# A change to a kernel

A Trainium2 kernel in raw Bass. Each change is traced through the code before it is run; then its result is given, and at the end why.

## The inputs

From the reference program:

~~~python
kernel_name = 'mk_decoder_postln_d1_seqx_r4_3c7790'
~~~

The reference program's inputs, by name, type and shape:

~~~text
x: float32 [4, 1024, 256]
ctx_768: float32 [4, 77, 192]
mask_BxS_bk0: bool [4, 1024]
L0_attn_Wqkv: float32 [768, 256]
L0_attn_Wout: float32 [256, 256]
L0_attn_Wpos: float32 [16, 4]
L0_attn_coeffs: float32 [4, 101]
L0_xattn_Wq: float32 [256, 256]
L0_xattn_Wkv: float32 [512, 192]
L0_ffn_Wg: float32 [8, 256]
L0_ffn_W1: float32 [8, 512, 256]
L0_ffn_b1: float32 [8, 512]
L0_ffn_A1: float32 [8, 16, 256]
L0_ffn_B1: float32 [8, 512, 16]
L0_ffn_W2: float32 [8, 256, 512]
L0_ffn_b2: float32 [8, 256]
L0_ffn_A2: float32 [8, 16, 512]
L0_ffn_B2: float32 [8, 256, 16]
L0_ffn_W3: float32 [8, 512, 256]
L0_ffn_b3: float32 [8, 512]
L0_ffn_A3: float32 [8, 16, 256]
L0_ffn_B3: float32 [8, 512, 16]
~~~

## The kernel

This version passes the check below. Parts that the changes do not touch are left out, as marked.

~~~python
import math
from contextlib import ExitStack
import numpy as np
import concourse.bass as bass
from concourse import mybir
F32 = mybir.dt.float32
BF16 = mybir.dt.bfloat16
I32 = mybir.dt.int32
U8 = mybir.dt.uint8
ALU = mybir.AluOpType
ACT = mybir.ActivationFunctionType
AXX = mybir.AxisListType.X
RMAX = bass.bass_isa.ReduceOp.max
P = 128
B, S, D = 4, 1024, 256
# ... lines 16 to 25 left out
NCH = T // CH
# ... lines 27 to 80 left out
def attention_space(nc, ctx):
    def sb(name, shape, dt=F32):
        return ctx.enter_context(nc.sbuf_tensor("sa_" + name, shape, dt))
    def sem(name):
        return ctx.enter_context(nc.semaphore("sa_" + name))
# ... lines 86 to 90 left out
    return {
# ... lines 92 to 105 left out
        "ps_o": [ctx.enter_context(nc.psum_tensor(f"sa_o{i}", [P, CH], F32)) for i in range(2)],
# ... lines 107 to 117 left out
def front(nc, io, cc, cs, sa, block):
    with ExitStack() as ctx:
        def sb(name, shape, dt=F32):
            return ctx.enter_context(nc.sbuf_tensor("qp_" + name, shape, dt))
        def sem(name):
            return ctx.enter_context(nc.semaphore("qp_" + name))
# ... lines 124 to 161 left out
        use = {name: j for j, name in enumerate(SPARE)}
# ... lines 163 to 208 left out
        def _(pe):
            def fill(name):
# ... lines 211 to 245 left out
                elif kind == "top":
                    pe.wait_ge(set_up, 2)
                    last = nc.tensor.matmul(out[0:1, 0:P], cs["top"][:, 0:1], cc["ident"][:, :], start=True, stop=True)
                elif kind == "early_top":
                    pe.wait_ge(bound_done, 1)
                    last = nc.tensor.matmul(out[0:1, 0:64], k_early[0:64, 0:1], cc["ident"][0:64, 0:64], start=True, stop=True)
# ... lines 252 to 290 left out
            def key_bound():
# ... lines 292 to 294 left out
                nc.tensor.matmul(ps_u[0][0:1, 0:64], k_top[0:64, 0:1], cc["ident"][0:64, 0:64], start=True, stop=True
# ... lines 296 to 374 left out
        def _(dve):
# ... lines 376 to 386 left out
            def drain(name):
                kind, k, bank = name.rstrip("0123"), int(name[-1]) if name[-1].isdigit() else 0, spare(name)
                dve.wait_ge(spare_filled, use[name] + 1)
                if kind == "mix":
                    last = nc.vector.tensor_copy(combined[:, :], bank[:TAPS, :H])
                elif kind == "table":
                    nc.vector.tensor_copy(table[:, :], bank[:RES, 0:H])
                    last = nc.vector.reduce_max(peak[:, :], bank[:H, P:P + RES], AXX)
                elif kind == "line":
                    dve.wait_ge(spare_drained, use["table"] + 1)
                    last = nc.vector.tensor_scalar(line[:, k * 512:(k + 1) * 512], bank[:H, :], peak[:, 0:1], 4.0,
                                                   ALU.subtract, ALU.mult)
                elif kind == "keys":
                    last = nc.vector.tensor_copy(cs["k_rows"][:, k, :], bank[:, 0:B * NK])
                elif kind == "gram":
                    last = nc.vector.tensor_tensor(cs["gram"][:, k, :], bank[:, 0:P], cs["same16"][:, :], ALU.mult)
                elif kind == "values":
                    dve.wait_ge(set_up, 1)
                    for b in (2 * k, 2 * k + 1):
                        last = nc.vector.tensor_copy(
                            cc["v_all"][:, b, :].rearrange("p (h e) -> p h e", e=32)[:, :, 0:HD],
                            bank[:NK, b % 2 * D:(b % 2 + 1) * D].rearrange("p (h e) -> p h e", e=HD))
                elif kind == "image":
                    dve.wait_ge(spare_drained, use[f"keys{k}"] + 1)
                    last = nc.vector.tensor_tensor(cs["product"][:, k, :], bank[:, 0:B * NK], cs["k_rows"][:, k, :], ALU.mult)
                elif kind == "norm":
                    last = nc.vector.reduce_max(cs["norms"][:, k:k + 1], bank[:, 0:B * NK], AXX)
                elif kind == "top":
                    last = nc.vector.reduce_max(cs["top"][0:1, 1:2], bank[0:1, 0:P], AXX)
                elif kind == "early_top":
                    last = nc.vector.reduce_max(k_early[0:1, 1:2], bank[0:1, 0:64], AXX)
                elif kind == "early_shift":
                    last = nc.vector.tensor_copy(k_early[:, 2:3], bank[:, 0:1])
                else:
                    last = nc.vector.tensor_copy(cs["top"][:, 2:3], bank[:, 0:1])
# ... lines 422 to 518 left out
def self_attention(nc, io, cc, sa, block):
    with ExitStack() as ctx:
        def sb(name, shape, dt=F32):
            return ctx.enter_context(nc.sbuf_tensor("sa_" + name, shape, dt))
        def sem(name):
            return ctx.enter_context(nc.semaphore("sa_" + name))
# ... lines 525 to 717 left out
def cross_constants(nc, ctx):
    arena = ctx.enter_context(nc.sbuf_tensor("arena", [P, ARENA], F32))
    space = CrossSpace(arena)
    cc = {
        "arena": arena,
        "ident": space.take(P, P), "ones": space.take(P, P),
# ... lines 724 to 728 left out
        "flag": ctx.enter_context(nc.sbuf_tensor("flag", [P, 1], I32)),
        "w_loaded": ctx.enter_context(nc.semaphore("cross_w_loaded")),
        "den_loaded": ctx.enter_context(nc.semaphore("den_loaded")),
        "rec_done": ctx.enter_context(nc.semaphore("rec_done")),
        "rec_stored": ctx.enter_context(nc.semaphore("rec_stored")),
        "oc0_loaded": ctx.enter_context(nc.semaphore("oc0_loaded")),
        "x10_loaded": ctx.enter_context(nc.semaphore("x10_loaded")),
    }
    return cc
def cross_setup_space(nc, ctx):
    def sb(name, shape, dt=F32):
        return ctx.enter_context(nc.sbuf_tensor("cs_" + name, shape, dt))
# ... lines 741 to 750 left out
def load_cross_constants(act, io, cc, cs):
    for dst, name in ((cs["ctx_a"], "ctxT_a"), (cs["ctx_b"], "ctxT_b"), (cs["wkv_a"], "wkvT_a"),
                      (cs["wkv_b"], "wkvT_b"), (cs["parity"], "parity"), (cs["same16"], "same16"),
                      (cs["mask8"], "mask"), (cc["ident"], "ident"),
# ... lines 755 to 771 left out
def moments_of(dve, nc, stats_done, stats_count, stats, moments, halves_done, before, done):
    gap = moments[:, :, 2]
    spread = moments[:, :, 3]
# ... lines 775 to 778 left out
    nc.vector.scalar_tensor_tensor(out=spread, in0=gap, scalar=0.25, in1=gap, op0=ALU.mult,
# ... lines 780 to 782 left out
    nc.vector.scalar_tensor_tensor(out=moments[:, :, 1], in0=moments[:, :, 1], scalar=1.0 / D, in1=spread,
# ... lines 784 to 788 left out
def misc_uses():
    order = [("project", 0, 0), ("project", 0, 1), ("x1T", 0, 0), ("x1T", 0, 1), ("q", 0, 0), ("q", 0, 1)]
    for n in range(NCH):
        after, before = n >= 1, n + 1 < NCH
        order += [("project", n + 1, 0)] if before else []
        order += [("project", n + 1, 1)] if before else []
        order += [("rank", n - 2, 0)] if n >= 2 else []
# ... lines 796 to 800 left out
    order += [("rank", NCH - 2, 0), ("x2T", NCH - 1, 0), ("x2T", NCH - 1, 1), ("gate", NCH - 1, 0), ("gateT", NCH - 1, 0),
              ("verdict", NCH, 0),
              ("rank", NCH - 1, 0)]
# ... lines 804 to 808 left out
def w2_pairs():
    return [(q, i, m) for q, i in ((1, 0), (0, 0), (0, 1), (1, 1)) for m in range(2)]
def routing_space(nc, ctx):
    def sb(name, shape, dt=F32):
        return ctx.enter_context(nc.sbuf_tensor("ro_" + name, shape, dt))
    return {
# ... lines 815 to 823 left out
        "best": sb("best", [P, TT]), "spread": sb("spread", [P, TT, RANKS]), "place": sb("place", [P, TT * 2]),
# ... lines 825 to 840 left out
        step(nc.vector.scalar_tensor_tensor(out=key[:, :, :], in0=equal[:, :, :], scalar=1.0 / 16,
                                            in1=ro["order"][:, :].unsqueeze(1).to_broadcast([P, TT, E_]),
                                            op0=ALU.add, op1=ALU.mult))
        code = ro["x2_all"][:, t, D + 2] if n == 0 else best[:, :]
        step(nc.vector.tensor_reduce(code, key[:, :, :], AXX, ALU.max))
        last = nc.vector.tensor_tensor(hot[:, t, n, :], key[:, :, :], code.unsqueeze(2).to_broadcast([P, TT, E_]),
                                       ALU.is_equal)
# ... lines 848 to 856 left out
    step(nc.vector.tensor_tensor(ro["before"][:, c + 1, :], ro["before"][:, c, :], ro["tally"][:, :], ALU.add))
# ... lines 858 to 868 left out
def rank(nc, ro, ps, c):
    t = slice(c * TT, (c + 1) * TT)
    nc.tensor.matmul(ps[:, 0:TT * RANKS], ro["tri"][:, :], ro["hot"][:, t, :, :].rearrange("p t n e -> p (t n e)"),
                     start=True, stop=False)
    for ahead in range(1, TT):
        nc.tensor.matmul(ps[:, ahead * RANKS:TT * RANKS], ro["ones"][:, :],
                         ro["hot"][:, c * TT:(c + 1) * TT - ahead, :, :].rearrange("p t n e -> p (t n e)"),
                         start=False, stop=False)
    return nc.tensor.matmul(ps[:, 0:TT * RANKS].rearrange("p (t m) -> p t m", m=RANKS), ro["ones"][:, :],
                            ro["before"][:, c, :].unsqueeze(1).to_broadcast([P, TT, RANKS]), start=False, stop=True)
def count(nc, ro, ps):
    last_at = (TT + NCH - 1) * RANKS
    nc.tensor.matmul(ps[:, TT * RANKS:last_at], ro["ones"][:, :], ro["before"][:, 1:, :].rearrange("p c m -> p (c m)"),
                     start=True, stop=True)
    total = ps[:, last_at:last_at + RANKS]
    nc.tensor.matmul(total, ro["ones"][:, :], ro["before"][:, NCH - 1, :], start=True, stop=False)
    for tile in range(NTT - TT, NTT):
        last = nc.tensor.matmul(total, ro["ones"][:, :], ro["hot"][:, tile, :, :].rearrange("p n e -> p (n e)"),
                                start=False, stop=(tile == NTT - 1))
    return last
# ... lines 889 to 893 left out
def find_places(nc, step, ro, c):
    t = slice(c * TT, (c + 1) * TT)
    spread, place = ro["spread"], ro["place"]
    for n in range(2):
        last = nc.vector.tensor_tensor(spread[:, :, n * E_:(n + 1) * E_], ro["joint"][:, :, :], ro["hot"][:, t, n, :], ALU.mult)
    step(last)
    step(nc.vector.tensor_reduce(place[:, :], spread[:, :, :].rearrange("p t (n e) -> p (t n) e", e=E_), AXX, ALU.add))
    return nc.vector.tensor_copy(ro["place_u"][:, t, :].rearrange("p t n -> p (t n)"), place[:, :])
def tabulate(nc, release, step, spread, known, ident, ro, ps, scratch):
    space, groups = CrossSpace(scratch), NCH * E_
# ... lines 904 to 906 left out
    both, tiles, earlier, fresh = (space.take(P, NCH, E_) for _ in range(4))
# ... lines 908 to 915 left out
    release(nc.vector.tensor_copy(counts.rearrange("p c n e -> p (c n e)"), ps[:, TT * RANKS:(TT + NCH) * RANKS]))
# ... lines 917 to 940 left out
    step(nc.vector.scalar_tensor_tensor(out=hot, in0=flat(end), scalar=lane, in1=begun, op0=ALU.is_gt, op1=ALU.mult))
# ... lines 942 to 944 left out
    table = spread(nc.vector.tensor_tensor(diagonal, picked[0:NT, :].unsqueeze(2).to_broadcast([NT, TABLES, NT]),
                                           ident[0:NT, 0:NT].unsqueeze(1).to_broadcast([NT, TABLES, NT]), ALU.mult))
    known(nc.vector.tensor_copy(ro["tile_expert"][:, :], table[0:1, 2, :]))
# ... lines 948 to 952 left out
def diagonal_of(scratch):
    space = CrossSpace(scratch)
# ... lines 955 to 967 left out
def cross_block(nc, io, cc, sa, ro, x2_all, big, stage, block):
    with ExitStack() as ctx:
        def sb(name, shape, dt=F32):
            return ctx.enter_context(nc.sbuf_tensor("cb_" + name, shape, dt))
        def sem(name):
            return ctx.enter_context(nc.semaphore("cb_" + name))
        wout, wq, wg, ident, ones, mask = (cc[n] for n in ("wout", "wq", "wg", "ident", "ones", "mask"))
# ... lines 975 to 987 left out
        f2, scratch = late.take(P, 2, 3 * D), late.take(P, 6 * D)
# ... lines 989 to 1000 left out
        ps_att = [ctx.enter_context(nc.psum_tensor(f"cb_att{i}", [P, 512], F32)) for i in range(2)]
        def low_bank(u, r):
            return ps_att[r][:, :] if u % 3 == 2 else ps_l[u % 3][:, r, :]
        misc = misc_uses()
        OH, OTOK, ATT = 0, HG, HG + TT
        misc_filled, att_filled = sem("misc_filled"), sem("att_filled")
# ... lines 1007 to 1020 left out
        def bank(kind, n, part):
            return ps_misc[misc[kind, n, part] % 2]
        def wait_bank(eng, kind, n, part):
            use = misc[kind, n, part]
            if use >= 2:
                eng.wait_ge(misc_drained[use % 2], use // 2)
        def wait_filled(eng, kind, n, part):
            eng.wait_ge(misc_filled, misc[kind, n, part] + 1)
        def wait_drained(eng, kind, n, part):
            use = misc[kind, n, part]
            eng.wait_ge(misc_drained[use % 2], use // 2 + 1)
        def drained(kind, n, part):
            return misc_drained[misc[kind, n, part] % 2]
        @block.sync
        def _(sp):
# ... lines 1036 to 1062 left out
            def load_w2(n):
                q, i, _ = w2_pairs()[2 * n]
# ... lines 1065 to 1081 left out
        def _(pe):
            def project(n, half):
# ... lines 1084 to 1086 left out
                out = bank("project", n, half)
# ... lines 1088 to 1092 left out
                last.then_inc(misc_filled, 1)
            def turn_x1(n):
                pe.wait_ge(masked, TT * (n + 1))
                for k in range(KT):
                    wait_bank(pe, "x1T", n, k)
                    for t in range(TT):
                        last = nc.tensor.transpose(bank("x1T", n, k)[:, t * P:(t + 1) * P],
                                                   x1m[:, t, k * P:(k + 1) * P], ident[:, :])
                    last.then_inc(misc_filled, 1)
            def queries(n):
                for k in range(KT):
                    wait_drained(pe, "x1T", n, k)
                for m in range(KT):
                    wait_bank(pe, "q", n, m)
                    for k in range(KT):
                        last = nc.tensor.matmul(bank("q", n, m)[:, :], wq[:, k, m * P:(m + 1) * P], xT[:, k, :],
                                                start=(k == 0), stop=(k == KT - 1))
                    last.then_inc(misc_filled, 1)
            def logits_of(n, j):
                k, a, i = pair_heads(j)
                use, b = 2 * LOW + PAIRS * n + j, n // 2
                if j % 4 == 0:
                    wait_drained(pe, "q", n, k)
                if n == 0 and j == 0:
                    pe.wait_ge(exp_done, LOW_A)
                    pe.wait_ge(low_copied, LOW_V)
                else:
                    pe.wait_ge(exp_done, LOW_A + PAIRS * n + j - 1)
                for h in range(2):
                    rows = slice(32 * (2 * i + h), 32 * (2 * i + h) + 32)
                    last = nc.tensor.matmul(ps_l[use % 2][:NK, h, :], k_pad[rows, k, a, b * NK:(b + 1) * NK],
                                            qT[rows, k, :], start=True, stop=True)
                last.then_inc(l_filled, 1)
            def outputs(n, g):
                b, use = n // 2, OH + g
                if n + use // 2 >= 1:
                    pe.wait_ge(att_drained[use % 2], n * (ATT // 2) + use // 2)
                pe.wait_ge(exp_done, LOW_A + PAIRS * n + 4 * (g // 2) + 2 + g % 2 + 1)
                slot = HPG * ((HG * n + g) % GROUPS)
                for h in range(HPG):
                    head = HPG * g + h
                    last = nc.tensor.matmul(ps_att[use % 2][32 * h:32 * h + 32, :], v_all[:, b, head * 32:head * 32 + 32],
                                            pT[:, slot + h, :], start=True, stop=True)
                last.then_inc(att_filled, 1)
            def turn_outputs(n, tiles):
                for i in range(2):
                    pe.wait_ge(att_drained[i], n * (ATT // 2) + HG // 2)
                for s in tiles:
                    use = OTOK + s
                    pe.wait_ge(att_drained[use % 2], n * (ATT // 2) + use // 2)
                    for g in range(HG):
                        last = nc.tensor.transpose(ps_att[use % 2][:, g * P:(g + 1) * P], oT[:, g, s * P:(s + 1) * P],
                                                   ident[:, :])
                    last.then_inc(att_filled, 1)
            def turn_x2(n):
                pe.wait_ge(normed2, TT * (n + 1))
                for k in range(KT):
                    wait_bank(pe, "x2T", n, k)
                    for t in range(TT):
                        last = nc.tensor.transpose(bank("x2T", n, k)[:, t * P:(t + 1) * P],
                                                   x2_all[:, n * TT + t, k * P:(k + 1) * P], ident[:, :])
                    last.then_inc(misc_filled, 1)
            def gate(n):
                for k in range(KT):
                    wait_drained(pe, "x2T", n, k)
                wait_bank(pe, "gate", n, 0)
                for k in range(KT):
                    for t in range(TT):
                        last = nc.tensor.matmul(bank("gate", n, 0)[32 * t:32 * t + 32, k * P:(k + 1) * P], wg[:, k, :],
                                                x2T[:, k, t * P:(t + 1) * P], start=True, stop=True)
                last.then_inc(misc_filled, 1)
            def turn_gates(n):
                wait_drained(pe, "gate", n, 0)
                wait_bank(pe, "gateT", n, 0)
                nc.tensor.transpose(bank("gateT", n, 0)[:, 0:P], gate_rows[:, :], ident[:, :]).then_inc(misc_filled, 1)
            def low_rank(u):
                w, k, q, i = low_pairs()[u]
                if u == 0:
                    pe.wait_ge(sa["f13_loaded"], 32)
                for r in range(2):
                    if u >= 3:
                        pe.wait_ge(low_copied if u - 3 in LOW_ON_VECTOR else exp_done, copies_before(u - 3) + r + 1)
                    rows = slice(32 * (2 * i + r), 32 * (2 * i + r) + 32)
                    nc.tensor.matmul(low_bank(u, r), f13[w][rows, q, k * P:(k + 1) * P], f13[w][rows, q, D:3 * D],
                                     start=True, stop=True).then_inc(l_filled, 1)
# ... lines 1178 to 1188 stand in the diff
                else:
                    pe.wait_ge(late_copied, u - 1)
                if u // 2 % 2 == 0:
                    pe.wait_ge(f2_loaded, 16 * (u // 4 + 2))
                else:
                    pe.wait_ge(ro["w2_loaded"], 16 * (u // 4 + 1))
# ... lines 1195 to 1200 stand in the diff
                        a = (2 * m + mm) * P
                        last = nc.tensor.matmul(ps_l[u % 2][:, r, mm * D:(mm + 1) * D], f2[rows, q, a:a + P],
                                                f2[rows, q, 2 * D:3 * D], start=False, stop=(mm == 1))
                last.then_inc(late_filled, 1)
            low_rank(0)
            low_rank(1)
            pe.wait_ge(sa["o_copied"], NSTEP // JT - 1)
            project(0, 0)
            low_rank(2)
            pe.wait_ge(sa["o_copied"], NSTEP // JT)
            project(0, 1)
            for u in range(3, 10):
                low_rank(u)
            turn_x1(0)
            low_rank(10)
            low_rank(11)
            queries(0)
            for u in range(12, LOW):
                low_rank(u)
            for n in range(NCH):
                if n == 0:
                    logits_of(0, 0)
                    logits_of(0, 1)
                if n + 1 < NCH:
                    project(n + 1, 0)
                logits_of(n, 2)
                logits_of(n, 3)
                if n + 1 < NCH:
                    project(n + 1, 1)
                logits_of(n, 4)
                logits_of(n, 5)
                outputs(n, 0)
                if n >= 2:
                    ranks(n - 2)
                outputs(n, 1)
                if n == NCH - 1:
                    turn_x2(n - 1)
                logits_of(n, 6)
                logits_of(n, 7)
                if n == NCH - 1:
                    gate(n - 1)
                elif n >= 1:
                    turn_x2(n - 1)
                outputs(n, 2)
                if n == NCH - 1:
                    turn_gates(n - 1)
                outputs(n, 3)
                if 1 <= n < NCH - 1:
                    gate(n - 1)
                if n + 1 < NCH:
                    turn_x1(n + 1)
                turn_outputs(n, (0, 1))
                if 1 <= n < NCH - 1:
                    turn_gates(n - 1)
                if n + 1 < NCH:
                    queries(n + 1)
                    logits_of(n + 1, 0)
# ... lines 1258 to 1265 stand in the diff
            pe.wait_ge(verdict, 1)
# ... lines 1267 to 1279 stand in the diff
            def exponentials(n, j):
                k, a, i = pair_heads(j)
                use, head = 2 * LOW + PAIRS * n + j, 8 * k + 4 * i + a
                group = HG * n + head // HPG
                act.wait_ge(l_filled, use + 1)
                if group >= GROUPS:
                    freed = group - GROUPS
                    act.wait_ge(att_filled, ATT * (freed // HG) + OH + freed % HG + 1)
                first = HPG * (group % GROUPS) + head % HPG
                nc.scalar.activation(pT[:, first:first + 3:2, :], ps_l[use % 2][:NK, :, :], ACT.Exp,
                                     bias=neg_shift[:NK, 0:1], scale=HD ** -0.5).then_inc(exp_done, 1)
            def copy_low(u):
                w, k, q, i = low_pairs()[u]
                for r in range(2):
                    act.wait_ge(l_filled, 2 * u + r + 1)
                    nc.scalar.activation(w13[w][:, 4 * q + 2 * i + r, k, :], low_bank(u, r), ACT.Copy).then_inc(exp_done, 1)
            def copy_w2(u):
                q, i, m = w2_pairs()[u]
                act.wait_ge(late_filled, u + 1)
                nc.scalar.activation(w2[:, 4 * q + 2 * i:4 * q + 2 * i + 2, 2 * m:2 * m + 2, :].rearrange("p r m c -> p r (m c)"),
                                     ps_l[u % 2][:, :, :], ACT.Copy).then_inc(late_copied, 1)
            def copy_x1(n):
                if n >= 1:
                    wait_filled(act, "q", n - 1, KT - 1)
                for k in range(KT):
                    wait_filled(act, "x1T", n, k)
                    nc.scalar.activation(xT[:, k, :], bank("x1T", n, k)[:, :], ACT.Copy
                                         ).then_inc(drained("x1T", n, k), 1)
            def copy_queries(n):
                if n >= 1:
                    act.wait_ge(l_filled, 2 * LOW + PAIRS * n)
                for k in range(KT):
                    wait_filled(act, "q", n, k)
                    nc.scalar.activation(qT[:, k, :], bank("q", n, k)[:, :], ACT.Copy
                                         ).then_inc(drained("q", n, k), 1)
            def copy_outputs(n, g):
                use = OH + g
                act.wait_ge(att_filled, ATT * n + use + 1)
                nc.scalar.activation(oT[:, g, :], ps_att[use % 2][:, :], ACT.Copy).then_inc(att_drained[use % 2], 1)
            def copy_x2(n):
                for k in range(KT):
                    wait_filled(act, "x2T", n, k)
                    nc.scalar.activation(x2T[:, k, :], bank("x2T", n, k)[:, :], ACT.Copy
                                         ).then_inc(drained("x2T", n, k), 1)
            for u in (0, 2, 3, 4, 5, 6, 8, 9):
                copy_low(u)
            for i in range(2):
                act.wait_ge(sa["o_stored"][i], 16 * NSTEP // JT // 2)
            copy_x1(0)
            copy_low(11)
            copy_queries(0)
            copy_low(14)
            def exp_gap(c):
                act.wait_ge(weighed, c + 1)
                nc.scalar.activation(ro["e"][:, :], ro["gap"][:, :], ACT.Exp).then_inc(weights_exp, 1)
            for n in range(NCH):
                for j in range(8):
                    if n >= 1 and j == 0:
                        continue
                    if n == NCH - 1 and j == 6:
                        copy_x2(n - 1)
                    exponentials(n, j)
                    if n >= 2 and j == 1:
                        exp_gap(n - 2)
                    if j == 5:
                        copy_outputs(n, 0)
                        copy_outputs(n, 1)
                if 1 <= n < NCH - 1:
                    copy_x2(n - 1)
                copy_outputs(n, 2)
                copy_outputs(n, 3)
                if n + 1 < NCH:
                    copy_x1(n + 1)
# ... lines 1353 to 1362 stand in the diff
            done = [0]
            def counted_step(instruction):
                done[0] += 1
                instruction.then_inc(dve_done, 1)
                return done[0]
            def step(instruction):
                dve.wait_ge(dve_done, counted_step(instruction))
            nc.vector.memset(exponent[:, :], -0.5)
            nc.vector.memset(eps[:, :], EPS).then_inc(set_up, 1)
            def moments_of_tiles(last, stats, moments, done_at):
                gap, spread = moments[:, :, 2], moments[:, :, 3]
                dve.wait_ge(dve_done, last)
                gap_at = counted_step(nc.vector.tensor_tensor(gap, stats[:, :, 1], stats[:, :, 4], ALU.subtract))
                counted_step(nc.vector.tensor_tensor(moments[:, :, 0:2], stats[:, :, 1:3], stats[:, :, 4:6], ALU.add))
                dve.wait_ge(dve_done, gap_at)
                spread_at = counted_step(nc.vector.scalar_tensor_tensor(out=spread, in0=gap, scalar=0.25, in1=gap,
                                                                        op0=ALU.mult, op1=ALU.mult))
                dve.wait_ge(dve_done, spread_at)
                nc.vector.tensor_scalar(moments[:, :, 0], moments[:, :, 0], 0.5, None, ALU.mult)
                nc.vector.scalar_tensor_tensor(out=moments[:, :, 1], in0=moments[:, :, 1], scalar=1.0 / D, in1=spread,
                                               op0=ALU.mult, op1=ALU.add).then_inc(done_at, 1)
            def add_projection(n, half):
                if half == 0:
                    dve.wait_ge(x_loaded[n % 2], 16 * (n // 2 + 1))
                wait_filled(dve, "project", n, half)
                nc.vector.tensor_tensor(x1[n % 2][:, 2 * half:2 * half + 2, :],
                                        bank("project", n, half)[:, :].rearrange("p (t d) -> p t d", t=2),
                                        x1[n % 2][:, 2 * half:2 * half + 2, :], ALU.add
                                        ).then_inc(drained("project", n, half), 1)
            def statistics1(n):
                for half in range(2):
                    wait_drained(dve, "project", n, half)
                for t in range(TT):
                    last = counted_step(nc.vector.bn_stats(stats[0][:, t, :], x1[n % 2][:, t, :]))
                return last
            def moments1(n, last):
                if n >= 1:
                    dve.wait_ge(kept, TT * n)
                moments_of_tiles(last, stats[0], moments[0], var_done)
            def normalise_masked(n):
                dve.wait_ge(rstd_masked_done, n + 1)
                if n >= 1:
                    wait_filled(dve, "x1T", n - 1, KT - 1)
                for t in range(TT):
                    nc.vector.tensor_scalar(x1m[:, t, :], x1[n % 2][:, t, :], moments[0][:, t, 0:1],
                                            rstd_masked[0][:, t:t + 1], ALU.subtract, ALU.mult).then_inc(masked, 1)
            def divide(n, tiles):
                for s in tiles:
                    use, tile = OTOK + s, n * TT + s
                    dve.wait_ge(att_filled, ATT * n + use + 1)
                    src = ps_att[use % 2][:, :].rearrange("p (h e) -> p h e", e=32)
                    last = counted_step(nc.vector.reciprocal(dinv[:, tile, :], src[:, :, HD]))
                    dve.wait_ge(dve_done, last)
                    nc.vector.tensor_tensor(
                        x2[:, s, :].rearrange("p (h e) -> p h e", e=HD), src[:, :, 0:HD],
                        dinv[:, tile, :].unsqueeze(2).to_broadcast([P, H, HD]), ALU.mult).then_inc(att_drained[use % 2], 1)
            def add_x1(n):
                dve.wait_ge(kept, TT * (n + 1))
                for i in range(2):
                    dve.wait_ge(att_drained[i], (n + 1) * (ATT // 2))
                return counted_step(nc.vector.tensor_tensor(x2[:, :, :], x2[:, :, :],
                                                            x2_all[:, n * TT:(n + 1) * TT, 0:D], ALU.add))
            def statistics2(n, summed):
                dve.wait_ge(dve_done, summed)
                for t in range(TT):
                    last = counted_step(nc.vector.bn_stats(stats[1][:, t, :], x2[:, t, :]))
                return last
            def moments2(n, last):
                moments_of_tiles(last, stats[1], moments[1], var2_done)
            def normalise2(n):
                dve.wait_ge(rstd2_done, 2 * n + 2)
                for t in range(TT):
                    nc.vector.tensor_scalar(x2_all[:, n * TT + t, 0:D], x2[:, t, :], moments[1][:, t, 0:1],
                                            rstd[1][:, t:t + 1], ALU.subtract, ALU.mult).then_inc(normed2, 1)
            def add_gates(n):
                wait_filled(dve, "gate", n, 0)
                if n >= 1:
                    wait_filled(dve, "gateT", n - 1, 0)
                step(nc.vector.tensor_copy(gate_half[:, :], bank("gate", n, 0)[:, 0:P]))
                nc.vector.tensor_tensor(gate_rows[:, :], bank("gate", n, 0)[:, P:2 * P], gate_half[:, :], ALU.add
                                        ).then_inc(drained("gate", n, 0), 1)
            def take_gates(n):
                wait_filled(dve, "gateT", n, 0)
                nc.vector.tensor_copy(logits[:, n * TT:(n + 1) * TT, :],
                                      bank("gateT", n, 0)[:, 0:P].rearrange("p (t e) -> p t e", e=32)[:, :, 0:E_]
                                      ).then_inc(drained("gateT", n, 0), 1)
            def choose_experts(c):
                wait_drained(dve, "gateT", c, 0)
                if c >= 1:
                    dve.wait_ge(chosen, c)
                choose(nc, step, ro, c).then_inc(chosen, 1)
                compare(nc, ro, c).then_inc(weighed, 1)
                dve.wait_ge(chosen, c + 1)
                if c + 1 < NCH:
                    tally(nc, step, ro, c)
            def empty_ranks(c):
                wait_filled(dve, "rank", c, 0)
                if c + 1 < NCH:
                    take_ranks(nc, step, ro, bank("rank", c, 0)).then_inc(drained("rank", c, 0), 1)
                    wait_drained(dve, "rank", c, 0)
                else:
                    step(take_ranks(nc, step, ro, bank("rank", c, 0)))
            def weigh_rows(c):
                dve.wait_ge(weights_exp, c + 1)
# ... lines 1467 to 1483 stand in the diff
                    dve.wait_ge(l_filled, 2 * u + r + 1)
                    nc.vector.tensor_copy(w13[w][:, 4 * q + 2 * i + r, k, :], low_bank(u, r)).then_inc(low_copied, 1)
            copy_low(1)
            add_projection(0, 0)
            add_projection(0, 1)
            last1 = statistics1(0)
            moments1(0, last1)
            copy_low(7)
            for i in range(2):
                dve.wait_ge(sa["o_stored"][i], 16 * NSTEP // JT // 2)
            normalise_masked(0)
            for u in (10, 12, 13, 15):
                copy_low(u)
            dve.wait_ge(cc["den_loaded"], 16 * B)
            nc.vector.reciprocal(rec[:, B - 1, :], den[:, B - 1, :]).then_inc(cc["rec_done"], 1)
            dve.wait_ge(consts_loaded, 16 * len(ROUTING_CONSTANTS))
            nc.vector.memset(ro["before"][:, 0, :], 0.0)
            step(nc.vector.tensor_copy(x2_all[:, :, D], ro["tokens"][:, :]))
            dve.wait_ge(cc["rec_done"], B)
            for n in range(NCH):
                if n >= 1:
                    divide(n - 1, (0, 1))
                    if n >= 2:
                        choose_experts(n - 2)
                    divide(n - 1, (2, 3))
                    summed = add_x1(n - 1)
                if n >= 1:
                    last2 = statistics2(n - 1, summed)
                if n + 1 < NCH:
                    add_projection(n + 1, 0)
                if n >= 1:
                    moments2(n - 1, last2)
                if n + 1 < NCH:
                    add_projection(n + 1, 1)
                    last1 = statistics1(n + 1)
                if n >= 1:
                    normalise2(n - 1)
                if n >= 2:
                    empty_ranks(n - 2)
                if n + 1 < NCH:
                    moments1(n + 1, last1)
                if n >= 2:
                    weigh_rows(n - 2)
                    place_rows(n - 2)
                if n + 1 < NCH:
                    normalise_masked(n + 1)
                if n >= 1:
                    add_gates(n - 1)
                    take_gates(n - 1)
            choose_experts(NCH - 2)
            divide(NCH - 1, range(TT))
            summed = add_x1(NCH - 1)
            moments2(NCH - 1, statistics2(NCH - 1, summed))
            empty_ranks(NCH - 2)
            weigh_rows(NCH - 2)
            place_rows(NCH - 2)
            normalise2(NCH - 1)
            nc.vector.reduce_max(worst[:, 0:1], rec[:, :, :].rearrange("p b c -> p (b c)"), AXX)
            last = counted_step(nc.vector.reduce_max(worst[:, 1:2], dinv[:, :, :].rearrange("p t h -> p (t h)"), AXX))
            dve.wait_ge(dve_done, last)
            nc.vector.tensor_scalar(good[:, :], worst[:, :], 1.0 / TINY, None, ALU.is_le).then_inc(verdict, 1)
            add_gates(NCH - 1)
            take_gates(NCH - 1)
            choose_experts(NCH - 1)
            wait_filled(dve, "verdict", NCH, 0)
            few_at = counted_step(nc.vector.tensor_reduce(few[:, :], bank("verdict", NCH, 0)[:, 0:2], AXX, ALU.min))
            dve.wait_ge(dve_done, few_at)
            nc.vector.tensor_scalar(cc["flag"][:, :], few[:, :], P - 0.5, None, ALU.is_lt).then_inc(ro["flag_set"], 1)
            weigh_rows(NCH - 1)
            empty_ranks(NCH - 1)
            place_rows(NCH - 1)
            make_tables()
            dve.sem_inc(ro["tables_made"], 1)
        @block.gpsimd
        def _(pool):
            def scale(n):
                pool.wait_ge(o_loaded[n % 2], 64 * (n // 2 + 1))
                nc.gpsimd.tensor_tensor(oc[n % 2][:, :, :], oc[n % 2][:, :, :], recb[n % 2][:, :, :],
                                        ALU.mult).then_inc(scaled, 1)
            def root1(n):
# ... lines 1564 to 1614 left out
def exact_attention(nc, io, cc, ro, x2_all, big, block):
    with ExitStack() as ctx:
        space = CrossSpace(big)
        logits = ro["logits"]
        def sem(name):
            return ctx.enter_context(nc.semaphore("ex_" + name))
        flag = cc["flag"]
        wout, wq, wg, mask, k_pad, v_all = (cc[n] for n in ("wout", "wq", "wg", "mask", "k_pad", "v_all"))
        ident = cc["ident"]
# ... lines 1624 to 1660 left out
        scratch = late.take(P, 6 * D)
# ... lines 1662 to 1730 left out
        def _(pe):
            pe.wait_ge(ro["flag_set"], 1)
            needed = pe.value_load(flag[0:1, 0:1], min_val=0, max_val=1)
            with pe.If(needed > 0):
# ... lines 1735 to 1740 left out
                with pe.Fori(0, HG * B) as g:
# ... lines 1742 to 1752 left out
                    nc.tensor.transpose(ps_t[:, :], peaks[:, :], ident[:, :]).then_inc(turned, 1)
# ... lines 1754 to 1769 left out
                with pe.Fori(0, B) as b:
                    for c in range(2):
# ... lines 1772 to 1780 left out
                        for m in range(KT):
                            for t in range(TT):
                                last = nc.tensor.transpose(ps_o[m][:, t * P:(t + 1) * P],
                                                           x1m[:, t, m * P:(m + 1) * P], ident[:, :])
# ... lines 1785 to 1792 left out
                        for t in range(TT):
# ... lines 1794 to 1803 left out
                            for h in range(H):
                                last = nc.tensor.transpose(
                                    ps_s[h // 8][:NK, h % 8 // 4, h % 4 * P:(h % 4 + 1) * P], probs[:, h, :], ident[:, :])
# ... lines 1807 to 1813 left out
                        for t in range(TT):
                            for g in range(HG):
                                last = nc.tensor.transpose(ps_s[t // 2][:, t % 2, g * P:(g + 1) * P],
                                                           oT[:, g, t * P:(t + 1) * P], ident[:, :])
                        last.then_inc(pe_phase, 1)
                        pe.wait_ge(dve_phase, DVE_PHASES * n + NORMED2)
                        for m in range(KT):
                            for t in range(TT):
                                last = nc.tensor.transpose(ps_o[m][:, t * P:(t + 1) * P],
                                                           x1m[:, t, m * P:(m + 1) * P], ident[:, :])
# ... lines 1824 to 1831 left out
                for c in range(NCH):
# ... lines 1833 to 1835 left out
                    last = rank(nc, ro, ps_s[0][:, 0, :], c)
                    if c == NCH - 1:
                        last = count(nc, ro, ps_s[0][:, 0, :])
                    last.then_inc(ranked, 1)
                pe.wait_ge(chosen, 2 * NCH + 1)
                nc.tensor.matmul(ps_s[0][:, 1, P:P + TABLES * NT], cc["ones"][0:NT, :], diagonal_of(scratch),
# ... lines 1842 to 1845 left out
        def _(dve):
            dve.wait_ge(ro["flag_set"], 1)
            needed = dve.value_load(flag[0:1, 0:1], min_val=0, max_val=1)
            with dve.If(needed > 0):
# ... lines 1850 to 1987 left out
                def spread(instruction):
# ... lines 1989 to 1991 left out
                tabulate(nc, route_step, route_step, spread, route_step, ident, ro, ps_s[0][:, 0, :], scratch)
# ... lines 1993 to 2058 left out
def experts(nc, io, cc, ro, x2_all, big, stage, block):
    with ExitStack() as ctx:
        def sb(name, shape, dt=F32):
            return ctx.enter_context(nc.sbuf_tensor("xp_" + name, shape, dt))
        def sem(name):
            return ctx.enter_context(nc.semaphore("xp_" + name))
        KH = HID // P
        XRING = 4
        ident, tile_expert = cc["ident"], ro["tile_expert"]
# ... lines 2068 to 2187 left out
        def _(pe):
            pe.wait_ge(ro["tables_made"], 2)
            def turn_x(s):
                pe.wait_ge(x_loaded[s % XRING], 16 * (s // XRING) + 16)
                pe.wait_ge(x_copied, s)
                for k in range(KT):
                    last = nc.tensor.transpose(ps_x[:, k, :], x[s % XRING][:, k * P:(k + 1) * P], ident[:, :])
# ... lines 2195 to 2259 left out
        def _(dve):
# ... lines 2261 to 2295 left out
            def spreads(c, last):
# ... lines 2297 to 2299 left out
                gap, spread = moments[i][:, :, 2], moments[i][:, :, 3]
# ... lines 2301 to 2304 left out
                spread_at = counted(nc.vector.scalar_tensor_tensor(out=spread, in0=gap, scalar=0.25, in1=gap,
# ... lines 2306 to 2308 left out
                nc.vector.scalar_tensor_tensor(out=moments[i][:, :, 1], in0=moments[i][:, :, 1], scalar=1.0 / D,
                                               in1=spread, op0=ALU.mult, op1=ALU.add).then_inc(var_done, 1)
# ... lines 2311 to 2328 left out
def decoder_layer(nc, io):
    def scratch(name, shape, dt=F32):
        io[name] = nc.dram_tensor(name, shape, dt).ap()
    scratch("line", [H, 2 * S])
    scratch("factor_line", [H, 2 * S])
    scratch("qstack", [2, (PARTS * HD + 1) * 8, T], BF16)
    scratch("kstack", [2, (PARTS * HD + 1) * 8, T], BF16)
    scratch("vpad", [T, H * VW])
    scratch("oT", [HG, P, T])
    scratch("rec", [H, T])
    scratch("sorted", [2 * E_ * T + 2 * P, ROW], I32)
    scratch("saved", [P, 4 * WSIZE])
    scratch("y_sum", [T + 2 * P, D])
# ... lines 2342 to 2364 left out
def constants():
# ... lines 2366 to 2372 left out
    return {
        "onehot": (np.arange(RES)[:, None] == index[None, :]).astype(np.float32),
        "ramp": ramp,
        "ident": np.eye(P, dtype=np.float32),
# ... lines 2377 to 2427 left out
~~~

## The check

Each version is built for the chip and then run in the instruction-level simulator with its race detector on. The run must end, and the outputs must be finite and agree with the reference within bounds. A version can fail by a data race, a semaphore race, a deadlock, NaN or inf, wrong values, a read of memory that it has not written, or a refusal by the build. The simulator fills memory that was never written with NaN and refuses most reads of bytes that still belong to an earlier tile.

## Change 1, to the kernel above

~~~diff
--- before.py
+++ after.py
@@ -1178,11 +1178,10 @@
             def ranks(c):
                 wait_bank(pe, "rank", c, 0)
                 pe.wait_ge(chosen, c + 1)
-                last = rank(nc, ro, bank("rank", c, 0), c)
+                rank(nc, ro, bank("rank", c, 0), c).then_inc(misc_filled, 1)
                 if c == NCH - 1:
-                    last = count(nc, ro, bank("rank", c, 0))
-                last.then_inc(misc_filled, 1)
-            def low_rank2(u):
+                    count(nc, ro, ps_att[0]).then_inc(misc_filled, 1)
+            def plain2(u):
                 q, i, m = w2_pairs()[u]
                 if u < 2:
                     pe.wait_ge(exp_done, LOW_A + PAIRS * NCH - 1 + u)
@@ -1195,6 +1194,8 @@
                 for r in range(2):
                     nc.tensor.matmul(ps_l[u % 2][:, r, :], ident[:, :], w2[:, 4 * q + 2 * i + r, 2 * m:2 * m + 2, :],
                                      start=True, stop=False)
+            def low_rank2(u):
+                q, i, m = w2_pairs()[u]
                 for mm in range(2):
                     for r in range(2):
                         rows = slice(32 * (2 * i + r), 32 * (2 * i + r) + 32)
@@ -1258,8 +1259,9 @@
                     logits_of(n + 1, 1)
                 turn_outputs(n, (2, 3))
             ranks(NCH - 2)
-            low_rank2(0)
-            low_rank2(1)
+            for u in range(3):
+                plain2(u)
+                low_rank2(u)
             turn_x2(NCH - 1)
             gate(NCH - 1)
             turn_gates(NCH - 1)
@@ -1267,13 +1269,17 @@
             wait_bank(pe, "verdict", NCH, 0)
             nc.tensor.matmul(bank("verdict", NCH, 0)[:, 0:2], ones[:, :], good[:, :],
                              start=True, stop=True).then_inc(misc_filled, 1)
+            plain2(3)
             ranks(NCH - 1)
-            low_rank2(2)
             low_rank2(3)
+            for u in range(4, 6):
+                plain2(u)
+                low_rank2(u)
             pe.wait_ge(verdict, 2)
             nc.tensor.matmul(bank("verdict", NCH, 0)[:, P:P + TABLES * NT], ones[0:NT, :], diagonal_of(scratch),
                              start=True, stop=True).then_inc(misc_filled, 1)
-            for u in range(4, 8):
+            for u in range(6, 8):
+                plain2(u)
                 low_rank2(u)
         @block.scalar
         def _(act):
@@ -1353,10 +1359,11 @@
                     copy_queries(n + 1)
                     exponentials(n + 1, 0)
             exp_gap(NCH - 2)
-            copy_w2(0)
+            for u in range(3):
+                copy_w2(u)
             copy_x2(NCH - 1)
             exp_gap(NCH - 1)
-            for u in range(1, 8):
+            for u in range(3, 8):
                 copy_w2(u)
         @block.vector
         def _(dve):
@@ -1467,17 +1474,20 @@
                 weigh(nc, step, ro, x2_all, c)
             def place_rows(c):
                 find_places(nc, step, ro, c).then_inc(placed, 1)
+            def wait_counted():
+                dve.wait_ge(misc_filled, len(misc) + 1)
             def make_tables():
                 def release(instruction):
                     instruction.then_inc(drained("rank", NCH - 1, 0), 1)
                     wait_drained(dve, "rank", NCH - 1, 0)
                 def spread(instruction):
                     instruction.then_inc(verdict, 1)
-                    dve.wait_ge(misc_filled, len(misc) + 1)
+                    dve.wait_ge(misc_filled, len(misc) + 2)
                     return table_of(bank("verdict", NCH, 0))
                 def known(instruction):
                     instruction.then_inc(ro["tables_made"], 1)
-                tabulate(nc, release, step, spread, known, ident, ro, bank("rank", NCH - 1, 0), scratch)
+                wait_counted()
+                tabulate(nc, release, step, spread, known, ident, ro, ps_att[0], scratch)
             def copy_low(u):
                 w, k, q, i = low_pairs()[u]
                 for r in range(2):
~~~

### Trace

1. The hunks in order.
 - `ranks`: the rank group and the count group each increment `misc_filled`. Count's output moves from the rank misc bank to `ps_att[0]`.
 - `plain2` is split from `low_rank2`. It has the waits and the identity matmuls into `ps_l[u % 2]`; `low_rank2` keeps the factor matmuls and `late_filled`.
 - PE tail: u = 0..2 before `turn_x2(NCH - 1)`; `plain2(3)` before `ranks(NCH - 1)`; u = 3, 4, 5 before the table matmul; u = 6, 7 after it.
 - ACT tail: `copy_w2` 0..2 before `copy_x2(NCH - 1)`, then 3..7 after `exp_gap(NCH - 1)`.
 - DVE: `wait_counted` at `len(misc) + 1`, the table wait at `len(misc) + 2`, and `tabulate` reads `ps_att[0]`.

2. Count's extent. `last_at = (TT + NCH - 1) * RANKS`. The queue text uses `TT` tiles in one 512-column bank, so TT = 4 with P = 128, and T = 4096 gives NCH = 8. RANKS is 2·E_; for E_ = 8 it is 16. Count writes columns 64:176 and then 176:192. `tabulate` reads `ps[:, TT * RANKS:(TT + NCH) * RANKS]`, that is 64:192, so every read column is written. `ps_att` is declared `[P, 512]` F32, one bank, and has room. A TensorE write to PSUM and a VectorE read from it are legal.

3. Accumulation in `ps_att[0]`. The first count matmul has `start=True, stop=True`. The total group then starts with `start=True` on its own columns and adds four tiles. The second start clears bits in the bank, not data, as the Trainium skill's PSUM page states. Columns 64:176 are complete and get no further add, so they stay. The rank group no longer shares its bank with count.

4. Is `ps_att[0]` free when count writes it? Its last users are in chunk 7. ACT `copy_outputs(7, 0)` and `copy_outputs(7, 2)` read it. DVE `divide` with s = 0 and 2 reads it (uses 4 and 6). Each of these increments `att_drained[0]`, four per chunk. `add_x1(7)` on DVE waits `att_drained[i]` ≥ `(n + 1) * (ATT // 2)` = 8·4 = 32, which covers both ACT's and DVE's reads. After that DVE reaches `choose_experts(NCH - 1)`, whose `choose` increments `chosen` to 8. PE's `ranks(7)` waits `chosen >= c + 1` = 8 before either group. The chain is ACT/DVE read, `att_drained`, DVE, `chosen`, PE. No reader overlaps the write, so a bank collision is excluded on that side.

5. Can count run beside a DVE access of the same bank? After `chosen` reaches 8, DVE reads the verdict bank, then the rank misc bank in `empty_ranks(7)`. Neither is `ps_att[0]`. `make_tables` calls `wait_counted()` before `tabulate`. PE writes nothing to `ps_att[0]` after count; the later PE work targets `ps_l` and the verdict bank.

6. The counts of `misc_filled`. Each misc use increments once, and `order` ends with `verdict` and `("rank", NCH - 1, 0)`. With L = `len(misc)`, verdict completes at L − 1 and rank at L, where `wait_filled` for rank waits. Count gives L + 1, matching `wait_counted`. The table matmul gives L + 2, matching `spread`. Could the rank wait be met by count's increment instead? Matmuls complete in program order on PE by the TensorE page, and PE alone increments this semaphore in the printed lines. Rank reaches L first. The old table value L + 1 fitted one increment for both groups, so the shift by one is right.

7. Inputs of count. `ro["before"][:, NCH - 1, :]` is written by `tally` of chunk 6, waited on through `step`, before `choose` of chunk 7. `hot` for the last tiles is what `chosen` = 8 announces, exactly as `rank` needs it. No input is new.

8. `release` still increments the rank bank's drained semaphore, now on a copy that reads `ps_att[0]`. Is the rank bank actually read out by then? `empty_ranks(7)` takes it with `step(...)`, which waits for completion, and DVE comes to `release` later. One increment still reaches the value `wait_drained` wants.

9. The `plain2` split. Its waits stand before its matmuls: u < 2 waits `exp_done`, otherwise `late_copied >= u - 1`, then the load semaphore. For u = 3 it waits `late_copied` ≥ 2, so `copy_w2(1)` has emptied `ps_l[1]`. Between `plain2(3)` and `low_rank2(3)` PE runs rank into a misc bank and count into `ps_att[0]`. Can their `start=True` destroy the open sum? The bits are cleared per bank, and `ps_l[1]` has its own banks, so no. `low_rank2(3)` then adds with `start=False`. ACT cannot read early: `copy_w2(3)` waits `late_filled >= 4`, which only `low_rank2(3)` supplies.

10. `plain2` reads and `copy_w2` overwrites the same `w2` slices. `copy_w2(u)` waits on the last factor matmul of u, after both plain matmuls. Slices of other u differ in (q, i) or m, so moving u = 2 earlier overwrites nothing that another plain matmul reads.

11. Circular waits in the tail. PE: `ranks(6)` needs `chosen` 7, which DVE gives right after the loop. `plain2(2)` needs `late_copied` 1. ACT gives it after `exp_gap(6)`, which needs `weighed` 7 from the same DVE call. ACT's `copy_w2(2)` needs `late_filled` 3, which PE gives before `turn_x2(7)`; then `copy_x2(7)` can proceed. `plain2(4)` needs `late_copied` 3, already supplied ahead of `exp_gap(7)`. `plain2(5)` needs 4, from `copy_w2(3)` after `exp_gap(7)`. That needs `weighed` 8, and `compare` on DVE does not wait for PE's rank. DVE's `weigh_rows(7)` needs `exp_gap(7)`, reachable once PE has run u = 0..2, `turn_x2(7)`, `gate(7)` and `turn_gates(7)`. PE then does u = 4 and 5 before waiting `verdict` 2, while DVE needs only count for that. No cycle closes among the printed lines.

12. The loads. u = 2 now demands `w2_loaded` ≥ 16 before `turn_x2(7)`. u = 4 demands `f2_loaded` ≥ 48 before the table matmul. The issue conditions inside and around `load_w2` are left out. If one depended on the chunk-7 routing or the tables, a hang would follow; nothing printed shows this. The values 32, 16, 48, 32 for u = 0, 2, 4, 6 fit four loads alternating between two semaphores, and each still guards the pair it guarded.

13. Names and scope. `low_rank2` recomputes `q, i, m`; `plain2` has its own. `last` is set in `low_rank2` before `.then_inc`. `rank` and `count` both return the last matmul, so `.then_inc` applies. `wait_counted` is defined before use. Every u from 0 to 7 is run once, in order, on PE and on ACT. The exact path calls `rank`, `count` and `tabulate` unchanged.

14. The riskiest new access is count's write to `ps_att[0]`. It is closed by `dve.wait_ge(att_drained[i], (n + 1) * (ATT // 2))` ahead of the `chosen` increment that `ranks` waits on. The read is closed by `dve.wait_ge(misc_filled, len(misc) + 1)`. The remaining doubt is the hidden load order of step 12. The forecast is a pass.

Verdict before the run: it passes the check (chance of passing: 86 in 100).

### Result

The version passed the check. It also gave the right result on a Trainium2 chip.

## Why change 1 passed

A near version failed with a data race:

~~~text
PsumBankConflict: PSUM bank conflict (core 0): DVE READ(cb_misc0) and the earlier PE WRITE(cb_misc0) both use PSUM bank 0, partitions 0-31, and nothing orders them: the earlier instruction is PE instruction #6092 and engine DVE is only synchronized with PE instructions through #6086.
Prior Instruction I-11338 :  PE Matmult out=[dt.float32@cb_misc0_set+176:[[512, 128], [1, 16]]] in=[dt.bfloat16@ro_hot_set+496:[[512, 128], [1, 16]], dt.bfloat16@ro_ones_set:[[128, 128], [1, 128]]] start_tensor_calc=False stop_tensor_calc=True tile_size=(128, 128) tile_position=(0, 0)  update:S[cb_misc_filled]++1
[cut]
~~~

From that version to this one:

~~~diff
--- before.py
+++ after.py
@@ -1181,5 +1181,5 @@
                 rank(nc, ro, bank("rank", c, 0), c).then_inc(misc_filled, 1)
                 if c == NCH - 1:
-                    count(nc, ro, bank("rank", c, 0)).then_inc(misc_filled, 1)
+                    count(nc, ro, ps_att[0]).then_inc(misc_filled, 1)
             def plain2(u):
                 q, i, m = w2_pairs()[u]
@@ -1488,5 +1488,5 @@
                     instruction.then_inc(ro["tables_made"], 1)
                 wait_counted()
-                tabulate(nc, release, step, spread, known, ident, ro, bank("rank", NCH - 1, 0), scratch)
+                tabulate(nc, release, step, spread, known, ident, ro, ps_att[0], scratch)
             def copy_low(u):
                 w, k, q, i = low_pairs()[u]
~~~

The change lets DVE start on the last rank result earlier. `rank` now increments `misc_filled` by itself, so `wait_filled(dve, "rank", c, 0)` in `empty_ranks(NCH - 1)` can pass while PE is still running `count`. That is safe only if `count` writes another bank or waits for that reader; `count(nc, ro, ps_att[0])` ensures the first.

The near version kept `count` in `bank("rank", c, 0)`. Its message names PE writing `cb_misc0_set+176`, 16 columns wide. This is the last `total` matmul, since `last_at` = (4 + 8 - 1)·16 = 176. The DVE reader had synchronised only through PE #6086, not #6092. The DVE instruction is not named; it is likely the read in `empty_ranks(NCH - 1)`.

The rule comes from the message and the PSUM page: two engines may not access one bank and quadrant unordered, even at disjoint columns. Before the change, one increment after `count` covered both groups.

The borrowed bank is free. `add_x1(NCH - 1)` waits for `att_drained[i]` at 8·4 = 32 before DVE raises `chosen` to 8, and `ranks` waits for that. `wait_counted()` holds the read in `tabulate` until `len(misc) + 1`.

The trace in hindsight. Steps 3 to 6 decided it: count in its own bank, that bank drained before `chosen` 8, and separate values for rank, count and table. Step 11 says "DVE needs only count for that". In fact `verdict` 2 also stands behind `weights_exp` at 8 in `weigh_rows(NCH - 1)` and `misc_filled` at L in `empty_ranks(NCH - 1)`. PE and ACT reach both without `verdict` 2, so no cycle follows. Step 12 rested on the left-out part of `load_w2`; the pass settles that doubt about a hang in the simulator, and the chip run gave the right result.

To carry over. When one completion increment over two matmul groups is split so that a reader may start after the first group, check that the second group writes a different PSUM bank or waits for that reader, that a different bank's former readers are drained first, and that every later wait value is shifted.
